# A change to a kernel

A Trainium2 kernel in raw Bass. Each change is traced through the code before it is run; then its result is given, and at the end why.

## The inputs

From the reference program:

~~~python
kernel_name = 'mk_seq_postln_d1_jaxref_r4_a786d5'
_drawn_inputs = setup_inputs
def setup_inputs(seed: int=0):
    np.random.seed(seed)
    _w = jnp.asarray
    def _L0_attn_setup():
        import jax, jax.numpy as jnp
        import numpy as np
        B, N, E, H = (2, 512, 256, 16)
        D = E // H
        LN_EPS = 1e-05
        key = jax.random.key(seed)
        k1, k2 = jax.random.split(key)
        x = jax.random.normal(k1, (B, N, E), dtype=jnp.float32)
        gamma = jnp.ones((E,), dtype=jnp.float32)
        beta = jnp.zeros((E,), dtype=jnp.float32)
        w_qkv = jax.random.normal(k2, (3 * E, E), dtype=jnp.float32) * E ** (-0.5)
        return {'x': x, 'gamma': gamma, 'beta': beta, 'w_qkv': w_qkv}
    _L0_attn_in = _L0_attn_setup()
    def _L0_ffn_setup():
        import jax, jax.numpy as jnp
        import numpy as np
        D_IN, D_HID = (256, 1024)
        def _ternary(key, shape):
            return jax.random.randint(key, shape, -1, 2).astype(jnp.float32)
        def _tlin(x, w, s):
            return jnp.einsum('bsi,oi->bso', x, w) * s
        key = jax.random.key(seed)
        ks = jax.random.split(key, 12)
        inv = lambda fan: 1.0 / np.sqrt(fan).astype(np.float32)
        return {'x': jax.random.normal(ks[0], (4, 512, D_IN), dtype=jnp.float32), 'w1_w': _ternary(ks[1], (D_HID, D_IN)), 'w1_s': jax.random.uniform(ks[2], (D_HID,), dtype=jnp.float32) * inv(D_IN), 'w2_w': _ternary(ks[3], (D_HID, D_IN)), 'w2_s': jax.random.uniform(ks[4], (D_HID,), dtype=jnp.float32) * inv(D_IN), 'h1_w': _ternary(ks[5], (D_HID, D_HID)), 'h1_s': jax.random.uniform(ks[6], (D_HID,), dtype=jnp.float32) * inv(D_HID), 'h2_w': _ternary(ks[7], (D_HID, D_HID)), 'h2_s': jax.random.uniform(ks[8], (D_HID,), dtype=jnp.float32) * inv(D_HID), 'w3_w': _ternary(ks[9], (D_IN, D_HID)), 'w3_s': jax.random.uniform(ks[10], (D_IN,), dtype=jnp.float32) * inv(D_HID)}
    _L0_ffn_in = _L0_ffn_setup()
    _d = {'L0_attn_x': _L0_attn_in['x'], 'L0_attn_gamma': _L0_attn_in['gamma'], 'L0_attn_beta': _L0_attn_in['beta'], 'L0_attn_w_qkv': _L0_attn_in['w_qkv'], 'L0_ffn_w1_w': _L0_ffn_in['w1_w'], 'L0_ffn_w1_s': _L0_ffn_in['w1_s'], 'L0_ffn_w2_w': _L0_ffn_in['w2_w'], 'L0_ffn_w2_s': _L0_ffn_in['w2_s'], 'L0_ffn_h1_w': _L0_ffn_in['h1_w'], 'L0_ffn_h1_s': _L0_ffn_in['h1_s'], 'L0_ffn_h2_w': _L0_ffn_in['h2_w'], 'L0_ffn_h2_s': _L0_ffn_in['h2_s'], 'L0_ffn_w3_w': _L0_ffn_in['w3_w'], 'L0_ffn_w3_s': _L0_ffn_in['w3_s']}
    _x0 = _d['L0_attn_x']
    _d['L0_attn_x'] = jax.random.normal(jax.random.fold_in(jax.random.key(seed), 1), (1, 4096, 256), dtype=_x0.dtype)
    del _x0
    return _d
def setup_inputs(seed=0):
    import zlib
    import numpy as np
    out = dict(_drawn_inputs(seed))
    spreads = {'L0_attn_gamma': (1.0, 0.2), 'L0_attn_beta': (0.0, 0.1)}
    factors = {'L0_ffn_w1_w': 8.0,
     'L0_ffn_w1_s': 8.0,
     'L0_ffn_w2_w': 8.0,
     'L0_ffn_w2_s': 8.0,
     'L0_ffn_h1_w': 8.0,
     'L0_ffn_h1_s': 8.0,
     'L0_ffn_h2_w': 8.0,
     'L0_ffn_h2_s': 8.0,
     'L0_ffn_w3_w': 8.0,
     'L0_ffn_w3_s': 8.0}
    for name, (base, spread) in spreads.items():
        noise = np.random.default_rng([zlib.crc32(name.encode()), seed]).standard_normal(out[name].shape)
        drawn = base * np.exp(spread * noise) if base else spread * noise
        out[name] = jnp.asarray(drawn.astype(out[name].dtype))
    for name, factor in factors.items():
        out[name] = (out[name] * factor).astype(out[name].dtype)
    return out
~~~

## The kernel

This version passes the check below. Parts that the changes do not touch are left out, as marked.

~~~python
import math
import concourse.bass as bass
from concourse import mybir
from contextlib import ExitStack
fp32 = mybir.dt.float32
fp32r = mybir.dt.float32r
int32 = mybir.dt.int32
ALU = mybir.AluOpType
ACT = mybir.ActivationFunctionType
AX = mybir.AxisListType
S, E, H, FF = 4096, 256, 16, 1024
D = E // H
P = 128
EC, FC = E // P, FF // P
QB = 512
NJ = S // QB
TI = QB // P
G, GH = 4, 4
GE = GH * D
NB = G * NJ
# ... lines 21 to 25 left out
MASK = -1e30
VW = D + 1
HALF = P // 2
NK, NKA = 12, 8
NQ, NQA = 6, 2
NV = 9
NM = 2
# ... lines 33 to 39 stand in the diff
DEVIATIONS = ((0, 1), (1, 3), (3, NJ))
WARM = 5
INTRO_UNITS = 6
# ... lines 43 to 48 left out
INTRO_QK = 2
# ... lines 50 to 53 left out
STEPS = [(B, t) for B in range(NB) for t in range(steps_of(B))]
# ... lines 55 to 58 left out
    return [[(t, 0, 0)], [(t, P, P), (t + 2, 3 * P, 0)], [(t, 2 * P, 2 * P)]][on]
def offset(B, t):
    return min(at for _, _, at in parts(B, t))
# ... lines 62 to 77 stand in the diff
        for B in range(INTRO_QK + 1, NB):
            first = next(s for s, items in enumerate(per_step) if any(b == B for b, _ in items))
            ahead, s = 0.0, first
            while s > 0 and ahead < STACK_AHEAD:
                s -= 1
                ahead += sum(self.cost(*item) for item in per_step[s])
# ... lines 84 to 89 left out
        for B in range(1, NB):
# ... lines 91 to 93 left out
            last.setdefault(START[B] - MAX_AHEAD, []).append(("neg", B))
            if B >= 2:
                turns.setdefault(START[B] - MAX_AHEAD + 1, []).append(("acc", B - 2))
                last.setdefault(START[B] - MAX_AHEAD + 2, []).append(("out", B - 2))
        after.setdefault(START[NB - 1] + 1, []).append(("acc", NB - 2))
# ... lines 99 to 117 stand in the diff
                     ("first", 0), ("acc", NB - 1), ("out", NB - 1)]
# ... lines 119 to 144 stand in the diff
        bank, former = {}, {}
        def take(use):
            nonlocal now
            kept = {("acc", NB - 1): FIRST, ("x1_turn", 0): 2, ("x1_turn", 1): 2}.get(use, 0)
            n = use[1] if use[0] == "first" else min(range(kept, NRING), key=lambda n: back[n])
            now = max(now, back[n] + 105)
            bank[use], former[use], holder[n], back[n] = n, holder[n], use, math.inf
            return n
        def by_scalar(n, ready, length):
            nonlocal act
            act = max(act, ready) + length
            back[n] = act + 180
        for op in self.ops:
            if op[0] == "score":
                width = (QB - offset(*STEPS[op[1]])) / QB
# ... lines 160 to 164 left out
            if op[0] == "unit":
                B, n = op[1:]
                i, c, p = maxima_of(B)[n]
                width = max_width(B, i, c) / QB
                taken = [take(("unit", B, n, a)) for a in range(2)]
                now += 231 * width
# ... lines 171 to 181 stand in the diff
            if op[0] in ("norm", "x1_turn"):
                for f in range(EC):
                    n = take(op + (f,))
                    now += 440
                    by_scalar(n, now + 195, 730)
# ... lines 187 to 189 left out
            if op[0] in LENGTHS:
                n = take(op)
                now += LENGTHS[op[0]][0]
                by_scalar(n, now + 195, LENGTHS[op[0]][1])
        return bank, former
    def cost(self, B, n):
        i, c, _ = maxima_of(B)[n]
# ... lines 197 to 211 stand in the diff
        due, total = {}, 0.0
        for item, cost in zip(queue, costs):
            total += cost
            due[START[item[0]] - MAX_AHEAD] = total
        width = [(QB - offset(B, t)) / QB for B, t in STEPS]
        out, at, done, goal = [], 0, 0.0, 0.0
        for s in range(len(STEPS)):
# ... lines 219 to 225 left out
            items = []
# ... lines 227 to 238 left out
    def count(self):
        self.bank, self.former = self.take_banks()
        self.order = {kind: [op[1] for op in self.ops if op[0] == kind] for kind in ("qk", "v", "maxT", "acc", "norm")}
        for kind in ("qk", "v", "maxT", "acc"):
            first = INTRO_QK if kind == "qk" else 0
            assert self.order[kind] == list(range(first, NU if kind == "v" else NB)), kind
PLAN = Schedule()
def block_kernel(nc, x, gamma, beta, wqk, wv, w1, s1, w2, s2, h1w, h1s, h2w, h2s, w3, s3, out):
    with ExitStack() as ctx:
        def sb(name, shape, dt=fp32):
            return ctx.enter_context(nc.sbuf_tensor(name, shape, dt))
        xres = sb("xres", [P, S // P, E])
        ident = sb("ident", [P, P])
# ... lines 252 to 254 left out
        early = [part.rearrange("p s a q -> p (s a q)").rearrange("p (c f) -> p c f", c=w.shape[0] // P)
# ... lines 256 to 280 left out
def attend(nc, x, gamma, beta, wqk, wv, xres, ident, eps, KB, QX, banks, ff_weights, low_bits, early, x1T, x1_mean,
           x1_rstd, ff_scales, scales, w3_scale, first_done):
    with ExitStack() as ctx:
        def sem(name):
            return ctx.enter_context(nc.semaphore(name))
        def sb(name, shape, dt=fp32):
            return ctx.enter_context(nc.sbuf_tensor(name, shape, dt))
# ... lines 288 to 296 left out
        wvg = sb("wvg", [P, G // 2, EC, 2 * GE])
        qk_hi = sb("qk_hi", [P, QB], fp32r)
# ... lines 299 to 310 stand in the diff
        low_rows = sb("low_rows", [P, 2])
        pick = sb("pick", [P, 2])
# ... lines 313 to 321 left out
        low_max = sb("low_max", [P, 1], int32)
        xn_two = PR[:, NPB - 1, :, :].rearrange("p h q -> p (h q)").rearrange("p (c i e) -> p c i e", c=2, i=TI)
# ... lines 324 to 330 stand in the diff
        wg_load = [sem(f"wg_load{g}") for g in range(G)]
        x_load = [sem(f"x_load{c}") for c in range(NJ)]
        zeroed = sem("zeroed")
        consts = sem("consts")
# ... lines 335 to 357 left out
        v_done = sem("v_done")
        mx_ready = sem("mx_ready")
# ... lines 360 to 365 stand in the diff
        mrow_done = sem("mrow_done")
        st_ready = sem("st_ready")
# ... lines 368 to 399 left out
        def ring_bank(*use):
            return banks[PLAN.bank[use]]
        def st_count(s, h):
            return GH * s + h + 1
        def mx_count(B, n, a):
            return PLAN.mx[B, n, a]
        def qk_count(B):
# ... lines 407 to 415 stand in the diff
        def weight_chunks():
            for w in ff_weights:
                r = WC // w.shape[1]
                for at in range(0, w.shape[0], P * r):
                    yield w[at:at + P * r, :].rearrange("(p r) f -> p (r f)", r=r).bitcast(int32)
# ... lines 421 to 423 left out
        def _(sp):
# ... lines 425 to 437 left out
            def fill(B, a, part, q_rows, k_rows, done):
                for to, at, stacked_rows in ((q_slot(B), 0, q_rows), (k_slot(B), GE, k_rows)):
                    for r in stacked_rows:
                        lo = HALF * a + D * r
                        sp.dma_start(to[lo:lo + D, :, :].rearrange("d p q -> d (p q)").bitcast(fp32),
                                     part[at + 2 * D * a:at + 2 * D * (a + 1), :].bitcast(fp32)).then_inc(done, 16)
# ... lines 444 to 469 left out
            for v, scale in enumerate(ff_scales[0:4]):
                sp.dma_start(scales[:, v, :], scale).then_inc(scale_load, 16)
            sp.dma_start(w3_scale[:, :], ff_scales[4].rearrange("(o e) -> o e", o=1).broadcast_to([P, E]))\
              .then_inc(scale_load, 16)
            for n, chunk in enumerate(weight_chunks()):
# ... lines 475 to 479 left out
                sp.dma_start(chunks[n % 2], chunk).then_inc(chunk_load[n % 2], 16)
            sp.wait_ge(or_done, n_chunks + 2)
            sp.dma_start(low_row[:, :], low_part[:, :]).then_inc(row_load, 16)
# ... lines 483 to 485 left out
            for g in range(2, G):
                sp.wait_ge(wg_load[g], 16)
# ... lines 488 to 501 stand in the diff
            pool.memset(mneg[:, :, :].bitcast(fp32), 0.0).then_inc(consts, 1)
            def split(B):
                pool.wait_ge(qk_copied, qk_count(B))
                if B > INTRO_QK:
# ... lines 506 to 514 left out
            def direct(B, k):
                p, side = divmod(k, 2)
                n = 4 * B + k
                hi, whole = direct_buffers[n % 2]
                pool.wait_ge(direct_copied, 2 * (n + 1))
                slot = (q_slot(B), k_slot(B))[side]
                pool.tensor_tensor(slot[:, p, :], whole[:, :], hi[:, :].bitcast(fp32), ALU.add).then_inc(direct_done, 1)
            def cut(s):
                off, n = offset(*STEPS[s]), len(parts(*STEPS[s]))
                pool.wait_ge(exp_done, st_count(s, GH - 1))
# ... lines 525 to 530 stand in the diff
                attn = sums[:, :, :, 0:D]
                pool.tensor_tensor(attn, attn, recip[:, :, :, :].broadcast_to([P, TI, GH, D]), ALU.mult)\
                    .then_inc(attn_done, 1)
                pool.wait_ge(attn_done, B + 1)
                own = xres[:, TI * j:TI * (j + 1), GE * g:GE * (g + 1)].rearrange("p i (h d) -> p i h d", h=GH)
                pool.tensor_tensor(own, own, attn, ALU.add)\
                    .then_inc(res_done, 1)
            for op in PLAN.ops:
                if op[0] == "qk":
                    split(op[1])
                if op[0] == "direct":
                    direct(op[1], op[2])
                if op[0] == "scale" and op[1] > 2:
# ... lines 544 to 549 stand in the diff
                        cut(op[1])
                    if (B, t) == (NB - 1, 0):
                        for dst, w, loaded in early:
                            pool.dma_start(dst, w.rearrange("(c p) f -> p c f", p=P)).then_inc(loaded, 16)
            for dst, w, loaded in early:
                pool.wait_ge(loaded, 16)
        @block.scalar
        def _(act):
            def deviation(n):
                first, last = DEVIATIONS[n]
# ... lines 560 to 564 left out
            def direct(B, k):
                side = k % 2
                n = 4 * B + k
                hi, whole = direct_buffers[n % 2]
# ... lines 569 to 575 left out
            def copy_xnt(c):
                for f in range(EC):
                    act.wait_ge(xnt_ready, EC * c + f + 1)
                    act.activation(xnT[:, f, QB * c:QB * (c + 1)], ring_bank("norm", c, f)[:, :], ACT.Identity,
                                   scale=gb[:, 0, f:f + 1], bias=gb[:, 1, f:f + 1]).then_inc(xnt_done, 1)
            def high_part(B):
                act.wait_ge(qk_ready, qk_count(B))
                if B == INTRO_QK:
                    act.wait_ge(direct_done, 4 * INTRO_QK)
# ... lines 585 to 587 left out
                act.activation(qk_hi[:, :], ring_bank("qk", B)[:, :], ACT.Copy,
                               scale=qscale[:, :]).then_inc(hi_done, 1)
                act.activation(qk_sb[:, :], ring_bank("qk", B)[:, :], ACT.Copy, scale=qscale[:, :])\
                   .then_inc(qk_copied, 1)
            def copy_v(u):
                act.wait_ge(v_ready, u + 1)
                if u >= NV:
                    last = 2 * NJ * ((u - NV) // NJ) + 2 * NJ - 1
                    act.wait_ge(av_done, START[last] + min(TI * ((u - NV) % NJ) + TI, steps_of(last)))
                act.activation(V[:, TI * (u % NV):TI * (u % NV + 1), :, 0:D],
# ... lines 598 to 608 stand in the diff
                    act.wait_ge(st_ready, st_count(START[B - NM + 1] - 1, GH - 1))
                act.activation(MR[:, B % NM, :], ring_bank("maxT", B)[:, :], ACT.Copy).then_inc(mrow_done, 1)
            def exponent(s, p):
# ... lines 612 to 619 left out
            def copy_acc(B):
                act.wait_ge(av_done, START[B + 1])
                if B == 0:
                    act.wait_ge(direct_done, 4 * INTRO_QK)
                if B >= 1:
                    act.wait_ge(at_ready, B)
                act.activation(acc_sb[:, :], ACC[:, :], ACT.Copy).then_inc(acc_done, 1)
            def copy_sums(B):
# ... lines 628 to 631 left out
                act.activation(sums[:, :, :, :], turned[:, :, :, 0:VW], ACT.Copy).then_inc(sums_done, 1)
            act.wait_ge(consts, 1)
# ... lines 634 to 636 left out
            for side in range(2):
                for c in range(EC):
                    once = wg[:, 0, c, GE * side:GE * (side + 1)].rearrange("e (a d p o) -> e p a o d", a=2, p=2, o=1)
                    for p in range(2):
# ... lines 641 to 647 stand in the diff
                    deviation(op[1])
                if op[0] == "norm":
                    copy_xnt(op[1])
                if op[0] == "direct":
                    direct(op[1], op[2])
# ... lines 653 to 668 left out
        def _(dve):
# ... lines 670 to 678 left out
            def inverse(n):
                first, last = DEVIATIONS[n]
                dve.wait_ge(std_done, n + 1)
                dve.reciprocal(rstd[:, first:last, :, :], std[:, first:last, :, :]).then_inc(rstd_done, 1)
            def normalise(c):
                dve.wait_ge(rstd_done, 1 if c == 0 else 2)
                for i in range(TI):
                    dve.tensor_scalar(xn_of(c)[:, i, :], xres[:, TI * c + i, :], mv[:, c, i, 0:1],
# ... lines 687 to 712 stand in the diff
                   .then_inc(rowmax_done, 1)
            def negate_maximum(B):
                dve.wait_ge(rowmax_done, B + 1)
# ... lines 716 to 734 left out
            def x1_inverse():
                value, turn = std[:, 0, :, :], std[:, 1, :, :]
                dve.wait_ge(x1_stat, 2 * TI)
                dve.tensor_scalar(value, x1_mean[:, :, 1:2], EPS, None, ALU.add).then_inc(x1_root, 1)
# ... lines 739 to 742 left out
                dve.tensor_scalar(x1_rstd[:, :, :].bitcast(int32), turn.bitcast(int32), -1.0, ROOT_BITS,
                                  ALU.mult, ALU.add).then_inc(x1_root, 1)
                for n in range(NEWTON):
# ... lines 746 to 751 left out
                    dve.scalar_tensor_tensor(out=x1_rstd[:, :, :], in0=turn, scalar=1.5, in1=x1_rstd[:, :, :],
                                             op0=ALU.add, op1=ALU.mult).then_inc(x1_root, 1)
# ... lines 754 to 758 left out
            def x1T_parts():
                dve.wait_ge(st_ready, st_count(START[NB - 2] - 1, GH - 1))
                for f in range(EC):
                    dve.wait_ge(x1t_ready, f + 1)
                    dve.tensor_copy(x1T[:, 0, f, :], ring_bank("x1_turn", f)[:, :]).then_inc(x1t_hi, 1)
# ... lines 764 to 766 left out
            def test_weights():
                dve.wait_ge(first_chunk, 16)
                for n in range(1, n_chunks):
# ... lines 770 to 772 left out
                    dve.tensor_tensor(ored, ored, chunks[n % 2], ALU.bitwise_or).then_inc(or_done, 1)
# ... lines 774 to 776 left out
                dve.tensor_reduce(low_max[:, :], ored, axis=AX.X, op=ALU.max).then_inc(or_done, 1)
# ... lines 778 to 780 left out
                dve.tensor_reduce(low_bits[:, :], low_row[:, :], axis=AX.X, op=ALU.max).then_inc(or_done, 1)
                dve.wait_ge(or_done, n_chunks + 3)
            def constants():
                dve.memset(ACC[:, :], 0.0).then_inc(acc_zero, 1)
                dve.wait_ge(consts, 2)
                dve.tensor_copy(ident_r[:, :], ident[:, :]).then_inc(ones_done, 1)
# ... lines 787 to 798 left out
                for side, scale in ((0, float(D) ** -0.5), (1, 1.0)):
                    dve.wait_ge(rows_done, side + 1)
                    dve.tensor_scalar(pick[:, side:side + 1], low_rows[:, side:side + 1], scale, None, ALU.mult)\
                       .then_inc(rows_done, 1)
# ... lines 803 to 809 stand in the diff
                if op[0] == "inverse":
# ... lines 811 to 818 stand in the diff
                    negate_maximum(op[1])
                if op[0] == "out":
# ... lines 821 to 830 left out
        def _(pe):
            def ring_free(*use):
                former = PLAN.former[use]
                if former is None:
                    return
                if former[0] == "score":
# ... lines 837 to 843 stand in the diff
                    pe.wait_ge(xnt_done, EC * former[1] + former[2] + 1)
                if former[0] == "qk":
                    pe.wait_ge(qk_copied, qk_count(former[1]))
                if former[0] == "direct":
                    pe.wait_ge(direct_copied, 2 * (4 * former[1] + former[2] + 1))
                if former[0] == "v":
                    pe.wait_ge(v_done, former[1] + 1)
                if former[0] == "maxT":
                    pe.wait_ge(mrow_done, former[1] + 1)
                if former[0] == "acc":
                    pe.wait_ge(sums_done, former[1] + 1)
# ... lines 855 to 863 stand in the diff
                    ring_free("norm", c, f)
                    for i in range(TI):
                        last = pe.transpose(ring_bank("norm", c, f)[:, P * i:P * (i + 1)],
                                            xn_of(c)[:, i, P * f:P * (f + 1)], ident[:, :])
# ... lines 868 to 887 left out
            def project_v(u):
# ... lines 889 to 896 left out
                for i in range(TI):
                    at = QB * j + P * i
                    for c in range(EC):
                        last = pe.matmul(ring_bank("v", u)[:, 2 * GE * i:2 * GE * (i + 1)], xnT[:, c, at:at + P],
                                         wvg[:, pair, c, :], start=(c == 0), stop=(c == EC - 1))
                last.then_inc(v_ready, 1)
# ... lines 903 to 911 stand in the diff
                    ring_free("unit", B, n, a)
                    pe.matmul(ring_bank("unit", B, n, a)[:, 0:width], q_slot(B)[rows(a), p, P * i:P * (i + 1)],
                              k_slot(chunk_block(B, c))[rows(a), p, 0:width], start=True, stop=True)\
                      .then_inc(mx_ready, 1)
# ... lines 916 to 922 left out
            def score(s, p):
# ... lines 924 to 926 left out
                for n, (tile, q, at) in enumerate(parts(B, t)):
# ... lines 928 to 934 left out
                    for a in range(2):
                        h = 2 * p + a
                        done = pe.matmul(ring_bank("score", s, h)[:, at:at + QB - q],
                                         k_slot(chunk_block(B, tile // TI))[rows(a), p, keys],
                                         q_slot(B)[rows(a), p, q:QB], start=False, stop=True)
                        if n == len(parts(B, t)) - 1:
                            done.then_inc(st_ready, 1)
# ... lines 942 to 964 left out
            def first_unit(n):
                o, at = divmod(n, 2)
# ... lines 967 to 985 left out
            pe.wait_ge(consts, 2)
# ... lines 987 to 1015 left out
def feed_forward_exact(nc, h1w, h2w, out, xres, ident, eps, banks, x1T, early, early_load, x1_mean, x1_rstd0,
                       s_sb, s3_sb, first_done):
    with ExitStack() as ctx:
        def sem(name):
            return ctx.enter_context(nc.semaphore("e_" + name))
        def sb(name, shape, dt=fp32):
            return ctx.enter_context(nc.sbuf_tensor("e_" + name, shape, dt))
        NB = NJ
# ... lines 1024 to 1036 left out
        NT = P // BLOCK
# ... lines 1038 to 1068 left out
        def unit(T, n):
# ... lines 1070 to 1072 left out
        def program():
            block = ctx_b.enter_context(nc.Block())
            @block.sync
            def _(sp):
                def move(T):
# ... lines 1078 to 1080 left out
                    source = turned[:, :].rearrange("a (i f r q) -> a r i f q", i=TI, f=EC, r=NT)
                    target = x1_rows[:, :, :].rearrange("a f (i c q) -> a c i f q", i=TI, c=NT)
                    for c in range(NT):
                        for r in range(NT):
                            for f in range(EC):
                                sp.dma_start(target[BLOCK * r:BLOCK * (r + 1), c, :, f, :],
                                             source[BLOCK * c:BLOCK * (c + 1), r, :, f, :]).then_inc(x1_moved, 16)
# ... lines 1088 to 1098 left out
            def _(pool):
# ... lines 1100 to 1103 left out
            def _(act):
# ... lines 1105 to 1113 left out
                def copy_x1T(T):
                    for f in range(EC):
                        act.wait_ge(x1_moved, moved(T))
                        act.activation(x1T[:, 0, f, :], x1_rows[:, f, :], ACT.Copy).then_inc(x1t_hi, 1)
                def gated_hi(T, o):
                    act.wait_ge(glu_done, FC * T + o + 1)
                    act.activation(hid[:, T % 2, 0, o, :], tmp[:, unit(T, o) % NTMP, :], ACT.Copy).then_inc(hi_done, 1)
# ... lines 1121 to 1123 left out
                for T in range(NB):
                    for o in range(FC):
# ... lines 1126 to 1130 left out
                        act.activation(tmp[:, unit(T, o) % NTMP, :], RING[2 * (o % 3)][:, :], ACT.Silu,
                                       scale=s_sb[:, 0, o:o + 1]).then_inc(silu_done, 1)
# ... lines 1133 to 1135 left out
                    for n in range(2 * FC):
# ... lines 1137 to 1139 left out
                        act.activation(tmp[:, u % NTMP, :], RING[(4 + n) % NR][:, :], ACT.Gelu,
                                       scale=s_sb[:, 2 + n // FC, n % FC:n % FC + 1]).then_inc(gelu_done, 1)
# ... lines 1142 to 1151 left out
            def _(dve):
# ... lines 1153 to 1160 left out
                def x1_normalise(T):
# ... lines 1162 to 1164 left out
                    for i in range(TI):
                        own = tokens(T)[i]
# ... lines 1167 to 1188 left out
                def y_statistics(T):
                    for i in range(TI):
                        dve.wait_ge(y_done, TI * T + i + 1)
                        dve.wait_ge(x1_kept, TI * T + i + 1)
                        dve.tensor_tensor(y[:, i, :], y[:, i, :], tokens(T)[i], ALU.add).then_inc(y_stat, 1)
# ... lines 1194 to 1207 left out
                def keep_first():
                    for i in range(TI):
                        own = tokens(0)[i]
                        dve.tensor_scalar(own, own, x1_mean[:, i, 0:1], x1_rstd0[:, i, :], ALU.subtract, ALU.mult)\
                           .then_inc(x1_kept, 1)
                def y_last(i):
# ... lines 1214 to 1218 left out
                    dve.tensor_tensor(y[:, i, :], y[:, i, :], tokens(T)[i], ALU.add).then_inc(y_stat, 1)
# ... lines 1220 to 1266 left out
            def _(pe):
                for loaded in early_load:
                    pe.wait_ge(loaded, 16)
                for T in range(NB):
# ... lines 1271 to 1284 left out
                    for n in range(2 * FC):
# ... lines 1286 to 1293 left out
                        for c in range(FC):
                            if o == 0:
                                pe.wait_ge(parts_done, unit(T, FC * layer) + c + 1)
# ... lines 1297 to 1305 left out
                    for i, c in order:
                        if i == 0:
                            pe.wait_ge(parts_done, unit(T, 2 * FC) + c + 1)
# ... lines 1309 to 1317 left out
def feed_forward(nc, w1, s1, w2, s2, h1w, h1s, h2w, h2s, w3, s3, out, xres, ident, eps, banks):
    with ExitStack() as ctx:
        sems = []
        def sem(name, kept=False):
            s = ctx.enter_context(nc.semaphore(name))
            if not kept:
                sems.append(s)
            return s
        def sb(name, shape, dt=fp32):
            return ctx.enter_context(nc.sbuf_tensor(name, shape, dt))
        NB = 1
# ... lines 1329 to 1372 left out
        def program(b):
            block = ctx_b.enter_context(nc.Block())
            @block.sync
            def _(sp):
# ... lines 1377 to 1382 left out
            def _(act):
# ... lines 1384 to 1395 left out
                for T in range(NB):
                    for o in range(FC):
# ... lines 1398 to 1401 left out
                        act.activation(gate[:, n % 2, :], RING[2 * (o % 3)][:, :], ACT.Silu,
                                       scale=s_sb[:, 0, o:o + 1]).then_inc(silu_done, 1)
# ... lines 1404 to 1407 left out
                    for layer in range(2):
                        for o in range(FC):
                            n = FC * layer + o
                            act.wait_ge(hid_ready, 2 * FC * T + n + 1)
                            act.activation(hid[:, (layer + 1) % 2, o, :], RING[(4 + n) % NR][:, :], ACT.Gelu,
                                           scale=s_sb[:, 2 + layer, o:o + 1]).then_inc(gelu_done, 1)
# ... lines 1414 to 1532 left out
def kernel(**inputs):
# ... lines 1534 to 1538 left out
    qk = w[0:2].transpose(1, 6, 5, 0, 3, 4, 2).reshape(G, P, EC, 2 * GE)
# ... lines 1540 to 1555 left out
    for name, a in laid.items():
        a = _np.ascontiguousarray(a)
        arrays[f"in_{name}_dram"] = a
        args.append(nc.dram_tensor(f"in_{name}_dram", a.shape, _mybir.dt.from_np(a.dtype), kind="ExternalInput").ap())
    for i, (shape, dtype) in enumerate(_OUTS):
        args.append(nc.dram_tensor(f"out_{i}_dram", shape, _mybir.dt.from_np(_np.dtype(dtype)), kind="ExternalOutput").ap())
# ... lines 1562 to 1564 left out
~~~

## The check

Each version is built for the chip and then run in the instruction-level simulator with its race detector on. The run must end, and the outputs must be finite and agree with the reference within bounds. A version can fail by a data race, a semaphore race, a deadlock, NaN or inf, wrong values, a read of memory that it has not written, or a refusal by the build. The simulator fills memory that was never written with NaN and refuses most reads of bytes that still belong to an earlier tile.

## Change 1, to the kernel above

~~~diff
--- before.py
+++ after.py
@@ -33,7 +33,9 @@
 NX = 6
 NPB = 3
 NRING = 7
-NRB = 3
+RELAY = 4 * QB
+DEFER = 2
+FULL_RELAYS = True
 MAX_AHEAD = 3
 STACK_AHEAD = 8.0
 LENGTHS = {"qk": (1900, 1100), "v": (1900, 500), "maxT": (600, 500), "acc": (600, 400), "direct": (1750, 1200)}
@@ -62,16 +64,19 @@
 def v_unit(B):
     return NJ * (B // (2 * NJ)) + B % NJ
 def maxima_of(B):
+    chunks = [B % NJ] + list(range(B % NJ))
     if B < INTRO_QK:
-        return [(i, c, p) for p in range(2) for i in range(TI) for c in range(B % NJ + 1)]
-    return [(i, c, p) for i in range(TI) for p in range(2) for c in range(B % NJ + 1)]
+        return [(i, c, p) for p in range(2) for i in range(TI) for c in chunks]
+    return [(i, c, p) for i in range(TI) for p in range(2) for c in chunks]
+def diagonal(B, n):
+    return maxima_of(B)[n][1] == B % NJ
 def max_width(B, i, c):
     return QB if c < B % NJ else P * (i + 1)
 class Schedule:
     def __init__(self):
         self.items = [(B, n) for B in range(NB) for n in range(len(maxima_of(B)))]
-        self.index = {item: at for at, item in enumerate(self.items)}
         self.ops = []
+        self.cut, self.left = [], {B: len(maxima_of(B)) for B in range(NB)}
         self.intro()
         per_step = self.spread()
         after, turns, last = {}, {}, {}
@@ -99,19 +104,17 @@
         last.setdefault(START[NB - 1] + 2, []).append(("out", NB - 2))
         for s, (B, t) in enumerate(STEPS):
             self.ops += [("score", s, 0), ("score", s, 1)]
-            units = []
-            for item in per_step[s]:
-                units.append(("unit",) + item)
-                if item[1] == len(maxima_of(item[0])) - 1:
-                    units.append(("rowmax", item[0]))
-            half = (len(units) + 1) // 2
-            self.ops += units[:half]
+            half = (len(per_step[s]) + 1) // 2
+            early = [item for item in per_step[s] if not diagonal(*item)][:half]
+            self.units(early)
             self.ops += after.get(s, [])
             if s > 0 and t == 0:
                 self.ops += [("av", s - 2), ("av", s - 1), ("acc_copy", B - 1)]
             elif s > 0 and t < steps_of(B) - 1:
                 self.ops.append(("av", s - 1))
-            self.ops += units[half:] + turns.get(s, []) + last.get(s, [])
+            rest = [item for item in per_step[s] if item not in early]
+            self.units(sorted(rest, key=lambda item: not diagonal(*item)))
+            self.ops += turns.get(s, []) + last.get(s, [])
             if (B, t) == (NB - 1, 4):
                 self.ops += [("x1",), ("test",)]
         self.ops += [("x1_turn",), ("av", len(STEPS) - 2), ("av", len(STEPS) - 1), ("acc_copy", NB - 1),
@@ -119,26 +122,62 @@
         self.ops += [("first", n) for n in range(1, FIRST)]
         self.relays()
         self.count()
+    def units(self, items):
+        for item in items:
+            self.ops.append(("unit",) + item)
+            self.cut = [(held, age + 1) for held, age in self.cut]
+            if diagonal(*item):
+                self.cut.append((item, 0))
+            self.left[item[0]] -= 1
+            done = item[0] if self.left[item[0]] == 0 else None
+            for held, age in list(self.cut):
+                if age >= DEFER or held[0] == done:
+                    self.ops.append(("tri",) + held)
+                    self.cut.remove((held, age))
+            if done is not None:
+                self.ops.append(("rowmax", done))
     def relays(self):
-        self.relay, after = {}, False
+        self.relay, self.copies, self.former_copy, after, at, held = {}, {}, {}, False, 0, []
+        self.index, self.opens, self.mx, done, copies = {}, {}, {}, 0, 0
         for op in self.ops:
             if op[0] == "score" or op[0] in COPIED:
                 after = False
             if op[0] == "av":
                 after = True
-            if op[0] == "unit" and after:
-                after = False
-                if maxima_of(op[1])[op[2]][1] < op[1] % NJ:
-                    self.relay[op[1:]] = len(self.relay)
-        self.mx, done = {}, 0
-        for item in self.items:
-            for a in self.heads(*item):
+            if op[0] == "unit":
+                B, n = op[1:]
+                i, c, _ = maxima_of(B)[n]
+                self.index[B, n] = len(self.index)
+                self.opens.setdefault(B, n)
+                width = max_width(B, i, c)
+                size = 2 * width if diagonal(B, n) else QB if after and FULL_RELAYS else 0
+                after = after and diagonal(B, n)
+                if size:
+                    at = 0 if at + size > RELAY else at
+                    self.relay[B, n] = at
+                    over = [h for h, lo, hi in held if lo < at + size and at < hi]
+                    self.former_copy[B, n] = over[-1] if over else None
+                    held = [(h, lo, hi) for h, lo, hi in held if h not in over] + [((B, n), at, at + size)]
+                    at += size
+                    copies += 2 if diagonal(B, n) else 1
+                    self.copies[B, n] = copies
+                if not diagonal(B, n):
+                    for a in self.heads(B, n):
+                        done += 1
+                        self.mx[B, n, a] = done
+            if op[0] == "tri":
                 done += 1
-                self.mx[item + (a,)] = done
+                for a in range(2):
+                    self.mx[op[1:] + (a,)] = done
+        self.first_max = {}
+        for item, count in self.mx.items():
+            self.first_max[item[0]] = min(count, self.first_max.get(item[0], count))
     def relayed(self, B, n, a):
-        return a == 0 and (B, n) in self.relay
+        return (B, n) in self.relay and (a == 0 or diagonal(B, n))
+    def copied(self, B, n, a):
+        return self.copies[B, n] - (1 if diagonal(B, n) and a == 0 else 0)
     def heads(self, B, n):
-        return (1, 0) if (B, n) in self.relay else (0, 1)
+        return (1, 0) if (B, n) in self.relay and not diagonal(B, n) else (0, 1)
     def take_banks(self):
         now, act, dve, ended = 0.0, 0.0, 0.0, {}
         back, holder = [0.0] * NRING, [None] * NRING
@@ -171,11 +210,14 @@
                 for a in self.heads(B, n):
                     b = taken[a]
                     if self.relayed(B, n, a):
-                        by_scalar(b, now + 195, 477)
-                        dve += 597
+                        by_scalar(b, now + 195, 50 + 427 * width)
+                        dve += 0 if diagonal(B, n) else 597
                     else:
-                        dve = max(dve, now + 195) + 64 + 533 * width + (100 if c == B % NJ else 0)
+                        dve = max(dve, now + 195) + 64 + 533 * width
                         back[b] = dve + 137
+            if op[0] == "tri":
+                i, c, _ = maxima_of(op[1])[op[2]]
+                dve += 64 + 1066 * max_width(op[1], i, c) / QB
             if op[0] == "av":
                 width = (QB - offset(*STEPS[op[1]])) / QB
                 now = max(now, ended[op[1]]) + 854 * width + 290
@@ -197,15 +239,20 @@
         return max_width(B, i, c) / (2.0 * QB)
     def intro(self):
         ops = self.ops
-        first = [("unit", 0, n) for n in range(len(maxima_of(0)))]
-        second = [("unit", 1, n) for n in range(INTRO_UNITS)]
+        first = [(0, n) for n in range(len(maxima_of(0)))]
+        second = [(1, n) for n in range(INTRO_UNITS)]
         half = len(first) // 2
         ops += [("warm",), ("stat", 0), ("inverse", 0), ("scale", 0), ("norm", 0), ("stat", 1), ("stat", 2),
                 ("inverse", 1), ("scale", 1), ("scale", 2), ("direct", 0, 0), ("direct", 0, 1), ("norm", 1),
                 ("direct", 0, 2), ("direct", 0, 3), ("stat", 3)]
-        ops += first[:half] + [("direct", 1, 0)] + first[half:] + [("rowmax", 0), ("neg", 0)]
+        self.units(first[:half])
+        ops += [("direct", 1, 0)]
+        self.units(first[half:])
+        ops += [("neg", 0)]
         ops += [("stat", c) for c in range(4, NJ)] + [("direct", 1, 1), ("norm", 2), ("direct", 1, 2), ("maxT", 0),
-                ("direct", 1, 3), ("qk", 2), ("v", 0)] + second + [("inverse", 2)]
+                ("direct", 1, 3), ("qk", 2), ("v", 0)]
+        self.units(second)
+        ops += [("inverse", 2)]
     def spread(self):
         queue = self.items[len(maxima_of(0)) + INTRO_UNITS:]
         costs = [self.cost(*item) for item in queue]
@@ -299,12 +346,11 @@
         qk_lo = sb("qk_lo", [P, QB], fp32r)
         qk_sb = sb("qk_sb", [P, QB])
         acc_sb = sb("acc_sb", [P, QB])
-        mx_sb = sb("mx_sb", [P, NRB, QB])
+        mx_sb = sb("mx_sb", [P, RELAY])
         pm = sb("pm", [P, 2, TI, 2, 2, NJ])
         rowmax = sb("rowmax", [P, NX, TI, 2, 2])
         mneg = sb("mneg", [P, TI, P], fp32r)
         ident_r = sb("ident_r", [P, P], fp32r)
-        below = sb("below", [P, QB])
         sums = sb("sums", [P, TI, GH, VW])
         recip = sb("recip", [P, TI, GH, 1])
         qscale = sb("qscale", [P, 1])
@@ -324,7 +370,7 @@
         w_rows = PR[:, 0, 0:2, :].rearrange("p h q -> p (h q)").rearrange("p (x y c f) -> p x y c f", x=2, y=2, c=EC)
         direct_buffers = ((qk_hi, qk_sb), (qk_lo, acc_sb))
         chunks = [xnT[:, 0, WC * slot:WC * (slot + 1)].bitcast(int32) for slot in range(2)]
-        low_row = below[0:1, 0:P]
+        low_row = qk_sb[0:1, 0:P]
         ored = xnT[:, 1, 0:WC].bitcast(int32)
         ACC = banks[NRING]
         const_load = sem("const_load")
@@ -360,6 +406,7 @@
         mx_done = sem("mx_done")
         rowmax_done = sem("rowmax_done")
         mx_copied = sem("mx_copied")
+        mx_cut = sem("mx_cut")
         mneg_hi = sem("mneg_hi")
         mneg_done = sem("mneg_done")
         mt_ready = sem("mt_ready")
@@ -407,9 +454,14 @@
             return B - INTRO_QK + 1
         def stack_count(B):
             return 8 * 16 * qk_count(B)
+        def copy_of(B, n):
+            i, c, _ = maxima_of(B)[n]
+            width, at = max_width(B, i, c), PLAN.relay[B, n]
+            heads = 2 if diagonal(B, n) else 1
+            return mx_sb[:, at:at + heads * width].rearrange("q (a k) -> q a k", a=heads)
         def xn_of(c):
             return xn_two[:, c - 1, :, :] if c in (1, 2) else xn_one[:, :, :]
-        relays = list(PLAN.relay)
+        triangles = {item: n + 1 for n, item in enumerate(i for i in PLAN.relay if diagonal(*i))}
         CUTS = [0]
         for B, t in STEPS:
             CUTS.append(CUTS[-1] + (t >= TI * (B % NJ)))
@@ -488,14 +540,11 @@
         @block.gpsimd
         def _(pool):
             pool.memset(ident[:, :], 0.0).then_inc(zeroed, 1)
-            pool.memset(below[:, :], 0.0).then_inc(zeroed, 1)
             pool.memset(qscale[:, :], float(D) ** -0.5).then_inc(zeroed, 1)
             pool.memset(eps[:, :], EPS).then_inc(consts, 1)
-            pool.wait_ge(zeroed, 3)
+            pool.wait_ge(zeroed, 2)
             pool.affine_select(out=ident[:, :], in_=ident[:, :], compare_op=ALU.not_equal, fill=1.0, base=0,
                                pattern=[[-1, P]], channel_multiplier=1).then_inc(consts, 1)
-            pool.affine_select(out=below[:, :], in_=below[:, :], compare_op=ALU.is_ge, fill=MASK, base=QB - P,
-                               pattern=[[-1, QB]], channel_multiplier=1).then_inc(consts, 1)
             pool.affine_select(out=qscale[:, :], in_=qscale[:, :], compare_op=ALU.is_gt, fill=1.0, base=GE,
                                pattern=[[0, 1]], channel_multiplier=-1).then_inc(consts, 1)
             pool.memset(V[:, :, :, D:VW], 1.0).then_inc(consts, 1)
@@ -525,6 +574,12 @@
                 corners = PR[:, s % NPB, :, off:off + n * P].rearrange("k h (n q) -> k h n q", n=n)
                 pool.affine_select(out=corners, in_=corners, compare_op=ALU.is_ge, fill=0.0, base=0,
                                    pattern=[[0, GH], [0, n], [1, P]], channel_multiplier=-1).then_inc(cut_done, 1)
+            def cut_maxima(B, n):
+                pool.wait_ge(mx_copied, PLAN.copied(B, n, 1))
+                corners = copy_of(B, n)
+                corners = corners[:, :, corners.shape[2] - P:corners.shape[2]]
+                pool.affine_select(out=corners, in_=corners, compare_op=ALU.is_ge, fill=MASK, base=0,
+                                   pattern=[[0, 2], [-1, P]], channel_multiplier=1).then_inc(mx_cut, 1)
             def attention_out(B):
                 g, j = divmod(B, NJ)
                 pool.wait_ge(recip_done, B + 1)
@@ -544,6 +599,8 @@
                     normalise(op[1])
                 if op[0] == "out":
                     attention_out(op[1])
+                if op[0] == "unit" and diagonal(*op[1:]):
+                    cut_maxima(op[1], op[2])
                 if op[0] == "score" and op[2] == 1:
                     B, t = STEPS[op[1]]
                     if t >= TI * (B % NJ):
@@ -598,11 +655,13 @@
                                ring_bank("v", u)[:, :].rearrange("p (i h d) -> p i h d", i=TI, h=VH),
                                ACT.Copy).then_inc(v_done, 1)
             def relay(B, n):
-                k = PLAN.relay[B, n]
-                act.wait_ge(mx_ready, 2 * PLAN.index[B, n] + 1)
-                if k >= NRB:
-                    act.wait_ge(mx_done, mx_count(*relays[k - NRB], 0))
-                act.activation(mx_sb[:, k % NRB, :], ring_bank("unit", B, n, 0)[:, :], ACT.Copy).then_inc(mx_copied, 1)
+                former = PLAN.former_copy[B, n]
+                for a in range(copy_of(B, n).shape[1]):
+                    act.wait_ge(mx_ready, 2 * PLAN.index[B, n] + a + 1)
+                    if former is not None and a == 0:
+                        act.wait_ge(mx_done, mx_count(*former, 0))
+                    copy = copy_of(B, n)[:, a, :]
+                    act.activation(copy, ring_bank("unit", B, n, a)[:, 0:copy.shape[1]], ACT.Copy).then_inc(mx_copied, 1)
             def copy_max(B):
                 act.wait_ge(mt_ready, B + 1)
                 if B >= NM:
@@ -641,7 +700,7 @@
                         act.activation(w_rows[:, side, p, c, :].rearrange("e (a r d) -> e a r d", a=2, r=4),
                                        once[:, p, :, :, :].broadcast_to([P, 2, 4, D]), ACT.Copy).then_inc(rows_set, 1)
             act.wait_ge(const_load, 32)
-            act.wait_ge(consts, 6)
+            act.wait_ge(consts, 5)
             act.wait_ge(rows_done, 6)
             for op in PLAN.ops:
                 if op[0] == "inverse":
@@ -687,26 +746,24 @@
                                       rstd[:, c, i, :], ALU.subtract, ALU.mult).then_inc(xn_done, 1)
             def maximum(B, n):
                 i, c, p = maxima_of(B)[n]
-                if n == 0 and B >= 2:
+                for a in PLAN.heads(B, n):
+                    if B >= 2 and mx_count(B, n, a) == PLAN.first_max[B]:
+                        dve.wait_ge(rowmax_done, B - 1)
+                    if PLAN.relayed(B, n, a):
+                        dve.wait_ge(mx_copied, PLAN.copied(B, n, a))
+                        source = copy_of(B, n)[:, 0, :]
+                    else:
+                        dve.wait_ge(mx_ready, 2 * PLAN.index[B, n] + a + 1)
+                        source = ring_bank("unit", B, n, a)[:, :]
+                    dve.reduce_max(pm[:, B % 2, i, a, p, 1 + c:2 + c], source, AX.X).then_inc(mx_done, 1)
+            def triangle_maximum(B, n):
+                i, _, p = maxima_of(B)[n]
+                if B >= 2 and mx_count(B, n, 0) == PLAN.first_max[B]:
                     dve.wait_ge(rowmax_done, B - 1)
-                for a in PLAN.heads(B, n):
-                    if PLAN.relayed(B, n, a):
-                        k = PLAN.relay[B, n]
-                        dve.wait_ge(mx_copied, k + 1)
-                        dve.reduce_max(pm[:, B % 2, i, a, p, 1 + c:2 + c], mx_sb[:, k % NRB, :], AX.X).then_inc(mx_done, 1)
-                        continue
-                    bank = ring_bank("unit", B, n, a)
-                    dve.wait_ge(mx_ready, 2 * PLAN.index[B, n] + a + 1)
-                    if c < B % NJ:
-                        dve.reduce_max(pm[:, B % 2, i, a, p, 1 + c:2 + c], bank[:, :], AX.X).then_inc(mx_done, 1)
-                        continue
-                    own = bank[:, 0:P * (i + 1)]
-                    dve.tensor_tensor_reduce(out=own, in0=own, in1=below[:, QB - P * (i + 1):QB], scale=1.0,
-                                             scalar=-3.0e38, op0=ALU.add, op1=ALU.max,
-                                             accum_out=pm[:, B % 2, i, a, p, 0:1]).then_inc(mx_done, 1)
+                dve.wait_ge(mx_cut, triangles[B, n])
+                dve.tensor_reduce(pm[:, B % 2, i, :, p, 0], copy_of(B, n), axis=AX.X, op=ALU.max).then_inc(mx_done, 1)
             def row_maximum(B):
-                last = len(maxima_of(B)) - 1
-                dve.wait_ge(mx_done, max(mx_count(B, last, a) for a in range(2)))
+                dve.wait_ge(mx_done, max(mx_count(B, n, a) for n in range(len(maxima_of(B))) for a in range(2)))
                 if B >= NX:
                     dve.wait_ge(mneg_done, B - NX + 1)
                 dve.tensor_reduce(rowmax[:, B % NX, :, :, :], pm[:, B % 2, :, :, :, 0:B % NJ + 1], axis=AX.X, op=ALU.max)\
@@ -803,7 +860,7 @@
                     dve.tensor_scalar(sign[:, side:side + 1], low_rows[:, side:side + 1], -2.0 * scale, scale, ALU.mult,
                                       ALU.add).then_inc(rows_done, 1)
             constants()
-            dve.wait_ge(consts, 6)
+            dve.wait_ge(consts, 5)
             for op in PLAN.ops:
                 if op[0] == "stat":
                     statistics(op[1])
@@ -811,8 +868,10 @@
                     inverse(op[1])
                 if op[0] == "scale" and op[1] <= 2:
                     normalise(op[1])
-                if op[0] == "unit":
+                if op[0] == "unit" and not diagonal(*op[1:]):
                     maximum(op[1], op[2])
+                if op[0] == "tri":
+                    triangle_maximum(op[1], op[2])
                 if op[0] == "rowmax":
                     row_maximum(op[1])
                 if op[0] == "neg":
@@ -837,7 +896,7 @@
                     pe.wait_ge(exp_done, st_count(former[1], former[2]))
                 if former[0] == "unit":
                     if PLAN.relayed(*former[1:]):
-                        pe.wait_ge(mx_copied, PLAN.relay[former[1:3]] + 1)
+                        pe.wait_ge(mx_copied, PLAN.copied(*former[1:]))
                     else:
                         pe.wait_ge(mx_done, mx_count(*former[1:]))
                 if former[0] == "norm":
@@ -855,9 +914,10 @@
                 if former[0] == "x1_turn":
                     pe.wait_ge(x1t_lo, former[1] + 1)
             def warm():
-                pe.wait_ge(consts, 3)
                 for _ in range(WARM):
-                    pe.matmul(ring_bank("norm", 0, 0)[:, :], ident[:, :], below[:, :], start=True, stop=True)
+                    for i in range(TI):
+                        pe.matmul(ring_bank("norm", 0, 0)[:, P * i:P * (i + 1)], ident[:, :], ident[:, :], start=True,
+                                  stop=True)
             def transpose_xn(c):
                 pe.wait_ge(xn_done, TI * (c + 1))
                 for f in range(EC):
@@ -903,9 +963,9 @@
             def maximum(B, n):
                 i, c, p = maxima_of(B)[n]
                 width = max_width(B, i, c)
-                if B < INTRO_QK and (i, c) == (0, 0):
+                if B < INTRO_QK and (i, c) == (0, B % NJ):
                     pe.wait_ge(direct_done, 4 * B + 2 * p + 2)
-                if B >= INTRO_QK and n == 0:
+                if B >= INTRO_QK and n == PLAN.opens[B]:
                     pe.wait_ge(hi_stacked, stack_count(B))
                     pe.wait_ge(lo_stacked, stack_count(B))
                 for a in range(2):
~~~

### Trace

1. Hunks in order.
- Constants: `NRB` goes. `RELAY = 4 * QB` (2048 words), `DEFER = 2` and `FULL_RELAYS` come.
- `maxima_of` puts the own chunk first, and `diagonal` is new.
- Each step emits off-diagonal units early, then diagonals, then the rest.
- `units` emits `tri` and `rowmax`. `relays` allocates a word ring and counts `mx`, `copies`, `index` and `opens`.
- `take_banks` changes only its time estimates and kinds.
- `mx_sb` is `[P, RELAY]`. `below` goes, and `low_row` moves into `qk_sb`.
- Semaphore `mx_cut` is new. `zeroed` drops to 2 and `consts` to 5.
- Pool gets `cut_maxima`. ScalarE `relay` copies one or two heads. VectorE gets `triangle_maximum`.
- PE changes `ring_free`, `warm` and the opening waits.

2. Constants. `zeroed` is incremented by the `ident` and `qscale` memsets: 2, matching `pool.wait_ge(zeroed, 2)`. `consts` gets eps 1, ident 2, qscale 3, V 4, mneg 5, and ScalarE and VectorE wait for 5. `warm` now reads only `ident`, and `pe.wait_ge(consts, 2)` precedes the PE operations. Its four 128-column matmuls stay in one 2 KiB bank. Space is unchanged: `mx_sb` gains 512 words and `below` frees 512.

3. `low_row = qk_sb[0:1, 0:P]`. Can the late DMA meet an old user? The last writer is `high_part(31)`, and the last reader should be Pool's split. The sync queue stacks block 31 before its weight chunks; the waits for that are left out. Both tensors are fp32, so the access type is unchanged.

4. Shapes for a diagonal with i = 2: width 384, two heads, size 768. `copy_of` gives `[P, 2, 384]`. The cut touches the last 128 columns with value q − k ≥ 0, which keeps k ≤ q as the old mask did. The operation is on SBUF, so it is legal on GpSimd. The reduction gives `[P, 2]` into `pm[:, B % 2, i, :, p, 0]`. Off-diagonals fill columns 1 to `B % NJ`, and `row_maximum` reads exactly 0 to `B % NJ`.

5. Counts. PE increments `mx_ready` twice per unit in operation order, and `index` follows that order. `copies` rises by 2 on a diagonal, so head 0 is `copies - 1`. `triangles` numbers diagonals in unit order, which is Pool's order. `first_max` finds VectorE's first write of a block, so the `pm` reuse wait covers a reordered start.

6. Can PE start (i=0, c=0, p=1) of block 1 before its own diagonal, which carries the `direct_done` wait? In step 0 early units such as n = 9 may precede n = 8. ScalarE's `high_part(2)` waits for `direct_done` 8. Six units (12 bank takes) and four score banks then follow on PE over seven banks. PE must reuse a bank that ScalarE released after `high_part(2)`, so q and k are ordered before the read. For later blocks `opens` picks the true first unit.

7. First ring trips, block 0: sizes 256, 512, 768, 1024. Units 0 to 2 sit at 0, 256 and 768. Unit 3 wraps to 0 and overlaps all three, with former unit 2. Its `tri` is emitted after unit 4, so ScalarE at unit 3 waits for a later list entry. VectorE does nothing at diagonal unit operations, and Pool cut unit 2 before reaching unit 3. This progresses. Unit 6 wraps to 0 and waits for unit 3, whose `tri` follows unit 5. Unit 7 at 768 waits for unit 5, whose `tri` is emitted after unit 7, again with nothing for VectorE between.

8. Could a relayed off-diagonal wait for a held triangle? VectorE would take `maximum` first and stall. Two diagonals and a relayed off-diagonal would have to be adjacent. With m off-diagonals and two diagonals in a step, one stays in `rest` only if m exceeds ceil((m+2)/2), so m ≥ 4. That is six units, and with two i = 3 diagonals a cost of 3, while the average is 528/544 ≈ 0.97. Small diagonals (256 each) do not overlap within 2048 words. Unlikely.

9. Could diagonal m overlap the diagonal k just before it, with an off-diagonal next? Then ScalarE's relay of m waits for `tri` k, which VectorE reaches only after the next unit. If that unit opens the next step, PE needs m's 2 banks, 4 score banks and 2 more: 8 against `NRING` 7. PE would wait for ScalarE, a cycle. One way to meet it is that `rest` ends with [k, m], and that m wraps onto k. For sizes 768 then 1024 that means k starts strictly between 256 and 1024. Blocks 9, 17 and 25 have one off-diagonal between diagonals, so a step [d, n, d] costing 1.375 can supply the pair. The ring offset then depends on earlier relays. The packing in `spread` is left out, so the meeting is possible but not shown.

10. `former_copy` takes `over[-1]`. An off-diagonal after a diagonal has the smaller `mx`, so a copy overlapping both could wait too little. This needs `rest` = [d, n] from at least four units and a large diagonal soon after. Over a whole ring turn, bank recycling orders the triangle; for a near successor that is not proved.

11. Block order. A step holding blocks B−2 and B would make VectorE wait on a later `rowmax`. Block 8 alone costs 2.5, so three blocks in one step look out of reach at about 1 per step. `neg` stays after the step's units, and the last unit flushes all triangles of its block.

12. Weighing. Values, shapes and counts close. What remains is schedule-dependent: the cycle of step 9, then the weak wait of step 10. Neither is reached in the intro trips that can be run by hand. The riskiest new access is ScalarE's overwrite of `mx_sb`, closed by `act.wait_ge(mx_done, mx_count(*former, 0))` wherever the former copy is the latest reduced. The forecast is a narrow pass, with deadlock the main alternative.

Verdict before the run: it passes the check (chance of passing: 60 in 100).

### Result

The version failed with a data race.

~~~text
RaceCondition: Single-core race (core 0)
WRITE(mx_sb) without proper synchronization with prior op READ(mx_sb) which is DVE instruction #161, but this WRITE is only synchronized with DVE instructions through #158.
Prior Instruction I-9872 : DVE TensorReduce wait:S[mx_cut]>=22 out=[dt.float32@pm_set+72:[[256, 128], [16, 2]]] in=[dt.float32@mx_sb_set:[[2048, 128], [384, 2], [1, 384]]] op=AluOpType.max axis=AxisListType.X  update:S[mx_done]++1
Current Instruction I-2444 : ACT Activation wait:S[mx_done]>=61 out=[dt.float32@mx_sb_set:[[2048, 128], [1, 512]]] in=[dt.float32@bank1_set:[[512, 128], [1, 512]], 0, 1, 0] func=ActivationFunctionType.Copy  update:S[mx_copied]++1
~~~

## Trying a fix

Step 10 found this fault. I-2444, head 0 of an i = 3 diagonal, waits for `mx_done` 61, the `over[-1]` count. DVE's #161 reads the 22nd triangle, two heads of 384 words, yet synchronization reaches only #158. The repair must wait for every overlapped copy's largest count.

~~~diff
--- before.py
+++ after.py
@@ -157,5 +157,5 @@
                     self.relay[B, n] = at
                     over = [h for h, lo, hi in held if lo < at + size and at < hi]
-                    self.former_copy[B, n] = over[-1] if over else None
+                    self.former_copy[B, n] = over
                     held = [(h, lo, hi) for h, lo, hi in held if h not in over] + [((B, n), at, at + size)]
                     at += size
@@ -659,6 +659,6 @@
                 for a in range(copy_of(B, n).shape[1]):
                     act.wait_ge(mx_ready, 2 * PLAN.index[B, n] + a + 1)
-                    if former is not None and a == 0:
-                        act.wait_ge(mx_done, mx_count(*former, 0))
+                    if former and a == 0:
+                        act.wait_ge(mx_done, max(mx_count(*item, 0) for item in former))
                     copy = copy_of(B, n)[:, a, :]
                     act.activation(copy, ring_bank("unit", B, n, a)[:, 0:copy.shape[1]], ACT.Copy).then_inc(mx_copied, 1)
~~~

Every range that a copy overwrites is now covered by the largest reduction count, and a copy dropped from `held` is covered through ScalarE's program order. Counts and space stay as they were. In the reported pattern the deferred `tri` precedes the next diagonal, so the stronger wait can be met. The risk left is a deadlock where `tri` comes after the waiting unit, as in step 9, or a later fault that this race hid. Chance of passing: 77 in 100.

The patched version passed the check.

The run confirms that waiting for the largest count over all of `over` cures the fault; the patched version was not run on a chip. That `tri` precedes the next diagonal, as the forecast says, rests on the left-out packing in `spread`. ScalarE may now wait longer before head 0, for words that only head 1 overwrites. The pass does not prove that step 9's cycle is out of reach under other packings.

## Why change 1 failed

The rule comes from the Trainium skill's architecture overview: engines run independently, and unsynced access to the same memory is a real hazard. Before the change, equal slots of `mx_sb` were reduced in relay order, so `relays[k - NRB]` covered the one former reader, and diagonals were reduced straight from their banks. A chip lacks the order too and could reduce overwritten scores; the size of the damage is not run.

The trace in hindsight. Step 10 named the weak wait and its shape but stopped at "for a near successor that is not proved", and step 12 ranked it below a deadlock and forecast a pass.

Two printed places would have carried it further. The sizes 768, 512 and 1024 from offset 0 force the wrap onto both entries. In `ring_free`, a relayed diagonal's banks are released by `pe.wait_ge(mx_copied, PLAN.copied(*former[1:]))`, so recycling those banks does not wait for the triangle's reduction. For the near successor that step 10 left unproved, recycling those banks therefore gives no order.

Its condition that `rest` be `[d, n]` from at least four units was also too narrow. `self.cut` carries a held triangle across steps, so a step that ends in a diagonal, followed by a step of two off-diagonals whose second is relayed after the `av`, also puts the `tri` after that relayed off-diagonal.

Step 12 named the `mx_done` wait as closing the riskiest access only where the former copy is the latest reduced, yet did not test that condition. Step 7 tested the wrap only in block 0, which has no off-diagonals.

The cycle of step 9 would apply equally to the patched version, whose waits are at least as strong; that version passed, so it was not met there.

To carry over. When a change makes a reader defer some items and a shared buffer is reused by overlap, check that the write is ordered after the last read of every overlapped entry. Where one engine makes these reads in order and counts them on one semaphore, a wait for the largest of their counts is enough, and the count of the last entry allocated need not be the largest.
